# A change to a kernel

A Trainium2 kernel in raw Bass for eight cores. Each change is traced through the code before it is run; then its result is given, and at the end why.

## The inputs

From the reference program:

~~~python
kernel_name = 'mk_cond_resid_d2_seqx_r8_51d876'
~~~

The reference program's inputs, by name, type and shape, before any split over the cores:

~~~text
x: float32 [8, 128, 256]
cond_2048: float32 [8, 256]
L0_cond_Wq: float32 [128, 128]
L0_cond_Wo: float32 [128, 128]
L1_cond_ada_w: float32 [256, 1536]
L1_cond_ada_b: float32 [1536]
L1_cond_qkv_w: float32 [256, 6144]
L1_cond_qkv_b: float32 [6144]
L1_cond_out_w: float32 [2048, 256]
L1_cond_out_b: float32 [256]
L1_cond_ffn_w1: float32 [256, 1024]
L1_cond_ffn_b1: float32 [1024]
L1_cond_ffn_w2: float32 [1024, 256]
L1_cond_ffn_b2: float32 [256]
~~~

## The kernel

This version passes the check below. Parts that the changes do not touch are left out, as marked.

~~~python
from contextlib import ExitStack
import concourse.bass as bass
from concourse import mybir
F32 = mybir.dt.float32
F32R = mybir.dt.float32r
ALU = mybir.AluOpType
ACT = mybir.ActivationFunctionType
AX = mybir.AxisListType
P = 128
CORES = 8
T = 256
D = 128
NH0, DK = 8, 16
NH1, DH = 16, 128
DIM, INNER, MLP = T, NH1 * DH, 4 * T
KT = DIM // P
NEG = 1e30
LN_EPS = 1e-6
HEAD_ROWS = 32
MASK_ROW = DK
MAX_ROW = DK + 1
TILES = 2
TILE_HEADS = NH0 // TILES
HALF_SCALE1 = float(DH) ** -0.25
ROW = 32
ROWS = P // ROW
PAIRS = NH1 // 2
HPG = 4
GROUPS = NH1 // HPG
MB = MLP // P
AT = 4
V_STEPS = (0, 3, 5)
SPLIT_MB = MB - 2
FIRST_BUSY, LN_BUSY = 6, (4, 3)
X_IN, W_REP, ROLES = 0, T, T + TILES * P
FRONT = ROLES + 3
MASK, TEMB, ADA_B, QKV_B, B1 = 0, T, T + 2, T + 14, T + 62
TABLE = T + 70
def row_roles():
    import numpy as np
    t = np.zeros((P, 3), np.float32)
    for j in range(TILE_HEADS):
        o = j * HEAD_ROWS
        t[o:o + DK, 0] = DK ** -0.5
        t[o + MASK_ROW] = NEG, -NEG, 1.0
        t[o + MAX_ROW, 1] = 1.0
    return t
def build_program(nc, front, table, rows, wo_t, ada_w, w_qk, w_v, w_out, w_1, w_2, out):
    ctx = ExitStack()
    with ctx:
        def sb(name, shape, dt=F32):
            return ctx.enter_context(nc.sbuf_tensor(name, shape, dt))
        semaphores = {}
        def s(name):
            if name not in semaphores:
                semaphores[name] = ctx.enter_context(nc.semaphore("s_" + name))
            return semaphores[name]
# ... lines 58 to 67 left out
        ident = sb("ident", [P, P])
        ada = sb("ada", [P, 3, KT, 2 * DIM])
        temb_wide = sb("temb_wide", [P, KT, ROW])
        mod_rows = sb("mod_rows", [P, 2, P])
        gate_rows = sb("gate_rows", [P, 2, P])
        mod = sb("mod", [P, 8])
# ... lines 74 to 77 left out
        moments = sb("moments", [P, 2, 2])
        deviation = sb("deviation", [P, 2])
        rstd = sb("rstd", [P, 2])
# ... lines 81 to 83 left out
        left = sb("left", [P, TILES, T])
        right = sb("right", [P, TILES, T])
        left_max = sb("left_max", [P, TILES, T])
        max_cols = sb("max_cols", [P, TILES, 2, P])
# ... lines 88 to 92 left out
        w1 = exp0[:, 0:4, :, :].rearrange("p h k t -> p (h k t)").rearrange("p (k n) -> p k n", k=KT)
        w2 = exp0[:, 4:8, :, :].rearrange("p h k t -> p (h k t)").rearrange("p (m n) -> p m n", m=MB)
        wqk = sb("wqk", [P, PAIRS, KT, 4, DH])
# ... lines 96 to 105 left out
        x2 = sb("x2", [P, DIM])
        warm = sb("warm", [P, 4])
        xn = sb("xn", [P, DIM])
        x1 = sb("x1", [P, KT, D])
        x2_t = sb("x2_t", [P, KT, D])
        result = sb("result", [P, DIM])
        prob = sb("prob", [P, 2, 2, D])
        prob_t = sb("prob_t", [P, 2, 2 * D])
        at = sb("at", [P, AT, 2, D])
        x_gate = sb("x_gate", [P, DIM])
        x_base = sb("x_base", [P, DIM])
        hidden = sb("hidden", [P, MB, D])
        hidden_h = sb("hidden_h", [P, MB, D], F32R)
        hidden_l = sb("hidden_l", [P, MB, D], F32R)
        banks = [ctx.enter_context(nc.psum_tensor(f"bank{i}", [P, 512], F32)) for i in range(8)]
        bank_z, bank_values, bank_warm = banks[4:6], banks[6], banks[7]
        bank_sums, bank_context, bank_out0 = (banks[0], banks[4]), (banks[1], banks[5]), banks[6]
        bank_rows, bank_mod, bank_gates = (banks[0], banks[3], banks[0]), (banks[1], banks[5]), [banks[i] for i in (3, 4, 5, 7)]
        bank_x1 = banks[4:6]
        bank_qk = banks[0:2]
        bank_v = banks[2]
        bank_s = banks[3:5]
        bank_t, bank_o = (banks[5], banks[0]), banks[7]
        bank_a = [banks[6]] * (PAIRS - 2) + [banks[1], banks[2]]
        bank_x2 = banks[3:5]
        bank_h = [banks[i] for i in (0, 1, 2, 5)]
        bank_f = banks[6]
        def three(pe, dst, ah, al, bh, bl, start, stop):
            pe.matmul(dst, al, bh, start=start, stop=False)
            pe.matmul(dst, ah, bl, start=False, stop=False)
            return pe.matmul(dst, ah, bh, start=False, stop=stop)
        def ln_moments(dve, l, src, ready, count):
            dve.wait_ge(ready, count)
            dve.bn_stats(stats[:, l, :], src).then_inc(s(f"ln_sums{l}"), 1)
            dve.wait_ge(s(f"ln_sums{l}"), 1)
            dve.bn_aggr(moments[:, l, :], stats[:, l, :]).then_inc(s(f"ln_moments{l}"), 1)
        def ln_deviation(act, l):
            if l == 0:
                act.wait_ge(s("epsilon"), 1)
            act.wait_ge(s(f"ln_moments{l}"), 1)
            act.activation(deviation[:, l:l + 1], moments[:, l, 1:2], ACT.Sqrt, bias=epsilon[:, :]).then_inc(s(f"ln_deviation{l}"), 1)
        def ln_normal(dve, l, src):
            dve.wait_ge(s(f"ln_deviation{l}"), 1)
            dve.reciprocal(rstd[:, l:l + 1], deviation[:, l:l + 1]).then_inc(s(f"ln_rstd{l}"), 1)
            dve.wait_ge(s(f"ln_rstd{l}"), 1)
            dve.tensor_scalar(xn[:, :], src, moments[:, l, 0:1], rstd[:, l:l + 1],
                              ALU.subtract, ALU.mult).then_inc(s(f"ln_normal{l}"), 1)
        def ln_turn(pe, l, bank):
            pe.wait_ge(s(f"ln_normal{l}"), 1)
            for k in range(KT):
                pe.transpose(bank[k][:, 0:P], xn[:, k * P:(k + 1) * P], ident[:, :]).then_inc(s(f"ln_turned{l}"), 1)
        def ln_modulate_act(act, l, bank, dst):
            act.wait_ge(s("modulation"), l + 1)
            act.wait_ge(s(f"ln_turned{l}"), 1)
            act.activation(dst[:, 0, :], bank[0][:, 0:P], ACT.Identity, bias=mod[:, 4 * l:4 * l + 1],
                           scale=mod[:, 4 * l + 2:4 * l + 3]).then_inc(s(f"ln_modulated{l}"), 1)
        def ln_modulate_dve(dve, l, bank, dst):
            dve.wait_ge(s("modulation"), l + 1)
            dve.wait_ge(s(f"ln_turned{l}"), 2)
            dve.tensor_scalar(dst[:, 1, :], bank[1][:, 0:P], mod[:, 4 * l + 3:4 * l + 4], mod[:, 4 * l + 1:4 * l + 2],
                              ALU.mult, ALU.add).then_inc(s(f"ln_modulated{l}"), 1)
        blk = ctx.enter_context(nc.Block())
        @blk.sync
        def _(sp):
            def load_ada(part):
                sp.dma_start(ada[:, part, :, :].rearrange("p k n -> p (k n)"), ada_w[part]).then_inc(s(f"ld_ada{part}"), 16)
            def load_qk(p):
                sp.dma_start(wqk[:, p, :, :, :].rearrange("p k w n -> p (k w n)"), w_qk[p])\
                  .then_inc(s(f"ld_qk{p}"), 16)
            def load_chunk(what, g):
                dst = (wv if what == "v" else wo)[:, g, :, :].rearrange("p a n -> p (a n)")
                sp.dma_start(dst, (w_v if what == "v" else w_out)[g]).then_inc(s(f"ld_{what}{g}"), 16)
            sp.dma_start(head[:, :], front).then_inc(s("ld_front"), 16)
            sp.dma_start(tab[:, :], table).then_inc(s("ld_table"), 16)
            sp.wait_ge(s("ld_front"), 16)
            load_ada(0)
            sp.dma_start(w_o[:, :, :, :], wo_t).then_inc(s("ld_w_o"), 16)
            load_qk(0)
            load_ada(1)
            load_qk(1)
            load_chunk("v", 0)
            sp.dma_start(row_b[:, :, :].rearrange("p a n -> p (a n)"), rows).then_inc(s("ld_rows"), 16)
            load_chunk("o", 0)
            load_qk(2)
            load_chunk("v", 1)
            load_qk(3)
            load_chunk("o", 1)
            load_qk(4)
            load_chunk("v", 2)
            load_ada(2)
            sp.wait_ge(s("weighed"), 2)
            sp.wait_ge(s("qk_biased"), 2)
            sp.dma_start(w2.rearrange("p m n -> p (m n)"), w_2).then_inc(s("ld_w2"), 16)
            sp.wait_ge(s("qk_biased"), 3)
            load_qk(5)
            load_chunk("o", 2)
            sp.wait_ge(s("qk_biased"), 4)
            load_qk(6)
            load_chunk("v", 3)
            sp.wait_ge(s("qk_biased"), 5)
            load_qk(7)
            load_chunk("o", 3)
            sp.wait_ge(s("qk_biased"), 6)
            sp.dma_start(w1.rearrange("p k n -> p (k n)"), w_1).then_inc(s("ld_w1"), 16)
            sp.wait_ge(s("result"), 1)
            sp.dma_start(out, result[:, :]).then_inc(s("stored"), 16)
            sp.wait_ge(s("stored"), 16)
        @blk.gpsimd
        def _(pool):
            pool.memset(ident[:, :], 0.0).then_inc(s("zeroed"), 1)
            pool.memset(ones_c[:, :, :], 0.0).then_inc(s("zeroed"), 1)
            pool.wait_ge(s("zeroed"), 2)
            pool.affine_select(out=ident[:, :], in_=ident[:, :], compare_op=ALU.not_equal, fill=1.0, base=0,
                               pattern=[[-1, P]], channel_multiplier=1).then_inc(s("constants"), 1)
            for a in range(2):
                pool.memset(ones_c[:, a, 16 * a:16 * a + 16], 1.0).then_inc(s("constants"), 1)
            pool.memset(max_cols[:, :, :, :], 0.0).then_inc(s("max_columns_zeroed"), 1)
            pool.memset(v_cols[:, :, :, :, :], 0.0).then_inc(s("value_columns_zeroed"), 1)
            pool.memset(epsilon[:, :], LN_EPS).then_inc(s("epsilon"), 1)
            pool.wait_ge(s("ld_table"), 16)
            for l in range(2):
                last = pool.tensor_scalar(mod_b[:, 4 * l:4 * l + 4], tab[:, ADA_B + 6 * l:ADA_B + 6 * l + 4], 1.0, 0.0,
                                          ALU.mult, ALU.add)
            last.then_inc(s("mod_b_copied"), 1)
            pool.wait_ge(s("mod_b_copied"), 1)
            scales = mod_b[:, :].rearrange("p (l i) -> p l i", l=2)[:, :, 2:4]
            pool.tensor_scalar(scales, scales, 1.0, None, ALU.add).then_inc(s("mod_b"), 1)
            pool.tensor_scalar(temb_wide[:, :, :], temb[:, :].unsqueeze(2).to_broadcast([P, KT, ROW]), 1.0, None, ALU.mult)\
                .then_inc(s("temb_wide"), 1)
            pool.tensor_scalar(qk_b[:, :].rearrange("p (h w) -> p w h", w=2),
                               qkv_b[:, 0:2 * NH1].rearrange("p (w h) -> p w h", w=2), HALF_SCALE1, None, ALU.mult)                .then_inc(s("qk_bias"), 1)
            pool.wait_ge(s("ln_modulated0"), KT)
            pool.wait_ge(s("rows_read"), 2)
            pool.tensor_tensor(gate_rows[:, 1, :], gate_rows[:, 0, :], row_b[:, 1, :], ALU.mult).then_inc(s("gate_bias_rows"), 1)
            pool.wait_ge(s("gates"), ROWS)
            for g in range(GROUPS):
                pool.wait_ge(s(f"ld_o{g}"), 16)
                pool.tensor_tensor(wo[:, g, :, :], wo[:, g, :, :],
                                   gate_bc[:, 0, :].unsqueeze(1).to_broadcast([P, HPG, DIM]), ALU.mult)\
                    .then_inc(s("weights_gated"), 1)
            for i in range(SPLIT_MB // 2):
                two = slice(2 * i, 2 * i + 2)
                pool.wait_ge(s("w2_gated"), i + 1)
                pool.tensor_scalar(w2_h[:, two, :], w2[:, two, :], 1.0, 0.0, ALU.mult, ALU.add).then_inc(s("w2_high"), 1)
                pool.wait_ge(s("w2_high"), i + 1)
                pool.tensor_tensor(w2_l[:, two, :], w2[:, two, :], w2_h[:, two, :].bitcast(F32), ALU.subtract)\
                    .then_inc(s("w2_split"), 1)
            pool.wait_ge(s("ln_modulated1"), KT)
            pool.tensor_tensor(x_base[:, :], x_base[:, :], x2[:, :], ALU.add).then_inc(s("x_base"), 1)
        @blk.tensor
        def _(pe):
            def keep_busy(n, bank):
                for _ in range(n):
                    pe.matmul(bank[:, 0:P], ones, ones, start=True, stop=True)
            def queries(g):
                if g == 0:
                    pe.wait_ge(s("ld_front"), 16)
                pe.matmul(bank_z[g][:, 0:T], w_rep[:, g, :], x_in[:, :], start=True, stop=True).then_inc(s("queries"), 1)
            def values():
                for k in range(2):
                    mm = pe.matmul(bank_values[:, k * P:(k + 1) * P], x_in[:, k * P:(k + 1) * P], w_q,
                                   start=True, stop=True)
                mm.then_inc(s("values"), 1)
            def scores_qk(g):
                pe.wait_ge(s("right"), g + 1)
                for k in range(2):
                    for j in range(TILE_HEADS):
                        o = HEAD_ROWS * j
                        if g == 1 and k == 0 and j == 2:
                            pe.wait_ge(s("value_columns"), 1)
                        mm = pe.matmul(banks[TILE_HEADS * g + j][:, k * T:(k + 1) * T],
                                       left[o:o + MAX_ROW, g, k * P:(k + 1) * P], right[o:o + MAX_ROW, g, :],
                                       start=True, stop=True)
                        if k == 1:
                            mm.then_inc(s("scores_q"), 1)
            def max_rows(g):
                pe.wait_ge(s("row_max"), TILE_HEADS * (g + 1))
                if g == 0:
                    pe.wait_ge(s("constants"), 3)
                for k in range(2):
                    mm = pe.transpose(banks[TILE_HEADS * g][:, k * P:(k + 1) * P], max_cols[:, g, k, :], ident[:, :])
                mm.then_inc(s("max_rows"), 1)
            def scores_kq(g):
                pe.wait_ge(s("left_with_max"), g + 1)
                for k in range(2):
                    for j in range(TILE_HEADS):
                        o = HEAD_ROWS * j
                        mm = pe.matmul(banks[TILE_HEADS * g + j][:, k * T:(k + 1) * T],
                                       right[o:o + MAX_ROW + 1, g, k * P:(k + 1) * P],
                                       left_max[o:o + MAX_ROW + 1, g, :], start=True, stop=True)
                        if k == 1:
                            mm.then_inc(s("scores_k"), 1)
            def rows_of(part, last=True):
                if part == 0:
                    pe.wait_ge(s("temb_wide"), 1)
                pe.wait_ge(s(f"ld_ada{part}"), 16)
                for k in range(KT):
                    for j in range(ROWS):
                        mm = pe.matmul(bank_rows[part][ROW * j:ROW * (j + 1), 0:P], temb_wide[:, k, :],
                                       ada[:, part, k, j * P:(j + 1) * P], start=(k == 0), stop=(last and k == KT - 1))
                if last:
                    mm.then_inc(s("rows"), 1)
            def gate_rows_of():
                rows_of(1, last=False)
                pe.wait_ge(s("ld_rows"), 16)
                for j in range(ROWS):
                    mm = pe.matmul(bank_rows[1][ROW * j:ROW * (j + 1), 0:P], ones[ROW * j:ROW * j + 1, 0:ROW],
                                   row_b[ROW * j:ROW * j + 1, 0, :], start=False, stop=True)
                mm.then_inc(s("rows"), 1)
            def turn_modulation(l):
                pe.wait_ge(s("rows_read"), 1 if l == 0 else 3)
                pe.transpose(bank_mod[l][:, 0:P], mod_rows[:, l, :], ident[:, :]).then_inc(s("modulation_turned"), 1)
            def spread():
                pe.wait_ge(s("rows_read"), 2)
                pe.wait_ge(s("gate_bias_rows"), 1)
                for a in range(2):
                    for j in range(ROWS):
                        mm = pe.matmul(bank_gates[j][:, a * P:(a + 1) * P], ones[ROW * j:ROW * j + 1, :],
                                       gate_rows[ROW * j:ROW * j + 1, a, :], start=True, stop=True)
                mm.then_inc(s("spread"), 1)
            def weigh(bank, a, k, columns):
                for half in range(2):
                    for j in range(4):
                        h = 4 * a + j
                        mm = pe.matmul(bank[32 * j:32 * j + 32, 0:P], columns(k, h, half),
                                       exp0[:, h, k, half * P:(half + 1) * P],
                                       start=(k == 0 and half == 0), stop=(k == 1 and half == 1))
                return mm
            def sums(a):
                pe.wait_ge(s("exps"), TILE_HEADS * (a + 1))
                for k in range(2):
                    mm = weigh(bank_sums[a], a, k, lambda k, h, half: ones_c[:, half, :])
                mm.then_inc(s("summed"), 1)
            def context(a):
                for k in range(2):
                    mm = weigh(bank_context[a], a, k, lambda k, h, half: v_cols[:, k, h, half, :])
                mm.then_inc(s("weighed"), 1)
            def add_input():
                pe.wait_ge(s("exps"), NH0 - 1)
                pe.matmul(bank_out0[:, 0:T], ident[:, :], x_in[:, :], start=True, stop=False)
            def project(a):
                pe.wait_ge(s("normalised"), a + 1)
                if a == 0:
                    pe.wait_ge(s("ld_w_o"), 16)
                for half in range(2):
                    mm = pe.matmul(bank_out0[:, half * P:(half + 1) * P], w_o[:, a, half, :], context0[:, a, :],
                                   start=False, stop=(a == 1 and half == 1))
                mm.then_inc(s("projected"), 1)
            def busy_after(h, bank):
                pe.wait_ge(s("row_max"), h)
                keep_busy(2, bank)
            keep_busy(FIRST_BUSY, bank_warm)
            for g in range(TILES):
                queries(g)
            values()
            keep_busy(1, bank_warm)
            scores_qk(0)
            scores_qk(1)
            for h in range(TILE_HEADS - 1):
                busy_after(h + 1, banks[h])
            max_rows(0)
            keep_busy(2, banks[1])
            scores_kq(0)
            for h in range(TILE_HEADS + 1, NH0 - 1):
                busy_after(h + 1, banks[h])
            max_rows(1)
            keep_busy(2, banks[5])
            scores_kq(1)
            sums(0)
            context(0)
            add_input()
            sums(1)
            context(1)
            project(0)
            project(1)
            rows_of(0)
            gate_rows_of()
            turn_modulation(0)
            keep_busy(2, bank_warm)
            ln_turn(pe, 0, bank_x1)
            keep_busy(2, bank_warm)
            def project_qk(p):
                pe.wait_ge(s(f"ld_qk{p}"), 16)
                if p >= 2:
                    pe.wait_ge(s("qk_biased"), p - 1)
                for w in range(4):
                    for k in range(KT):
                        mm = pe.matmul(bank_qk[p % 2][:, w * D:(w + 1) * D], wqk[:, p, k, w, :], x1[:, k, :],
                                       start=(k == 0), stop=(k == KT - 1))
                mm.then_inc(s("qk_products"), 1)
            def project_v(g):
                pe.wait_ge(s(f"ld_v{g}"), 16)
                if g:
                    pe.wait_ge(s("v_read"), g)
                for k in range(KT):
                    mm = pe.matmul(bank_v[:, :], x1[:, k, :], wv[:, g, k, :], start=(k == 0), stop=(k == KT - 1))
                mm.then_inc(s("v_products"), 1)
            def scores(p):
                if p >= 2:
                    pe.wait_ge(s("exps1"), p - 1)
                pe.wait_ge(s("qk_biased"), p + 1)
                if p == 0:
                    pe.wait_ge(s("residuals"), ROWS)
                for a in range(2):
                    mm = pe.matmul(bank_s[p % 2][:, a * D:(a + 1) * D], qk[:, p % 2, 2 * a, :], qk[:, p % 2, 2 * a + 1, :],
                                   start=True, stop=True)
                mm.then_inc(s("scores"), 1)
            def turn(p):
                pe.wait_ge(s("probs"), p + 1)
                if 1 <= p < PAIRS - 1:
                    pe.wait_ge(s("probs_t"), p)
                for a in range(2):
                    mm = pe.transpose(bank_t[p // (PAIRS - 1)][:, a * D:(a + 1) * D], prob[:, p % 2, a, :], ident[:, :])
                mm.then_inc(s("probs_turned"), 1)
            def attend(p):
                pe.wait_ge(s("probs_t"), p + 1)
                pe.wait_ge(s("v_read"), p // 2 + 1)
                if p == 0:
                    pe.wait_ge(s("layer0_kept"), 1)
                if 0 < p < PAIRS - 2:
                    pe.wait_ge(s("attention"), p)
                for a in range(2):
                    j = 2 * (p % 2) + a
                    mm = pe.matmul(bank_a[p][:, a * D:(a + 1) * D], v_sb[:, (p // 2) % 2, j * DH:(j + 1) * DH],
                                   prob_t[:, p % 2, a * D:(a + 1) * D], start=True, stop=True)
                mm.then_inc(s("attended"), 1)
            def out_project(p):
                pe.wait_ge(s("attention"), p + 1)
                if p % 2 == 0:
                    pe.wait_ge(s("weights_gated"), p // 2 + 1)
                for a in range(2):
                    mm = pe.matmul(bank_o[:, 0:DIM], at[:, p % AT, a, :], wo[:, p // 2, 2 * (p % 2) + a, :],
                                   start=(p == 0 and a == 0), stop=(p == PAIRS - 1 and a == 1))
                mm.then_inc(s("out_products"), 1)
            pe.wait_ge(s("ln_modulated0"), KT)
            project_qk(0)
            project_qk(1)
            spread()
            project_v(0)
            scores(0)
            scores(1)
            for p in range(PAIRS - 2):
                project_qk(p + 2)
                turn(p)
                if p in V_STEPS:
# ... lines 451 to 463 left out
            out_project(PAIRS - 1)
            rows_of(2)
            turn_modulation(1)
            keep_busy(LN_BUSY[0], bank_h[1])
            ln_turn(pe, 1, bank_x2)
            keep_busy(LN_BUSY[1], bank_h[1])
            def ffn_in(m):
                if m == 0:
                    pe.wait_ge(s("ln_modulated1"), KT)
                    pe.wait_ge(s("ld_w1"), 16)
                if m >= len(bank_h):
                    pe.wait_ge(s("hidden"), m - len(bank_h) + 1)
                for k in range(KT):
                    mm = pe.matmul(bank_h[m % len(bank_h)][:, 0:D], w1[:, k, m * P:(m + 1) * P], x2_t[:, k, :],
                                   start=(k == 0), stop=(k == KT - 1))
                mm.then_inc(s("hidden_products"), 1)
            def ffn_out(m):
                start, stop = m == 0, m == MB - 1
                if m < SPLIT_MB:
                    pe.wait_ge(s("w2_split"), m // 2 + 1)
                    pe.wait_ge(s("hidden_low"), m + 1)
                    three(pe, bank_f[:, 0:DIM], hidden_h[:, m, :], hidden_l[:, m, :], w2_h[:, m, :], w2_l[:, m, :],
                          start, stop)
                else:
                    pe.wait_ge(s("w2_gated"), m // 2 + 1)
                    pe.wait_ge(s("hidden"), m + 1)
                    mm = pe.matmul(bank_f[:, 0:DIM], hidden[:, m, :], w2[:, m, :], start=start, stop=stop)
                if m == MB - 1:
                    mm.then_inc(s("ffn_products"), 1)
            for m in range(3):
                ffn_in(m)
            for m in range(MB):
                if m + 3 < MB:
                    ffn_in(m + 3)
                ffn_out(m)
        @blk.scalar
        def _(act):
            act.activation(warm[:, 0:1], ones[:, 0:1], ACT.Exp)
            for g in range(TILES):
                act.wait_ge(s("left"), g + 1)
                act.activation(right[:, g, :], left[:, g, :], ACT.Identity, bias=role[:, 1:2], scale=role[:, 0:1])\
                   .then_inc(s("right"), 1)
            def exponentials(h):
                act.wait_ge(s("scores_k"), h + 1)
                act.activation(exp0[:, h, :, :].rearrange("p k t -> p (k t)"), banks[h][:, :], ACT.Exp)\
                   .then_inc(s("exps"), 1)
            def value_columns():
                act.wait_ge(s("values"), 1)
                act.wait_ge(s("value_columns_zeroed"), 1)
                v = bank_values[:, 0:2 * P].rearrange("p (k h e) -> p k h e", k=2, h=NH0)
                for half in range(2):
                    for k in range(2):
                        last = act.activation(v_cols[:, k, :, half, 16 * half:16 * half + 16], v[:, k, :, :], ACT.Copy)
                last.then_inc(s("value_columns"), 1)
            value_columns()
            for h in range(NH0):
                exponentials(h)
            def read_rows(part, dst):
                act.wait_ge(s("rows"), part + 1)
                act.activation(dst, bank_rows[part][:, 0:P], ACT.Copy).then_inc(s("rows_read"), 1)
            act.activation(warm[:, 2:3], ones[:, 0:1], ACT.Sqrt)
            read_rows(0, mod_rows[:, 0, :])
            ln_deviation(act, 0)
            ln_modulate_act(act, 0, bank_x1, x1)
            read_rows(1, gate_rows[:, 0, :])
            act.activation(warm[:, 0:1], ones[:, 0:1], ACT.Exp)
            act.activation(xm[:, :], bank_out0[:, 0:T], ACT.Copy).then_inc(s("layer0_kept"), 1)
            act.wait_ge(s("spread"), 1)
            for j in range(ROWS):
                act.activation(gate_bc[:, j // 2, j % 2 * P:(j % 2 + 1) * P], bank_gates[j][:, 0:P], ACT.Copy)\
                   .then_inc(s("gates"), 1)
            def softmax_exp(p):
                act.wait_ge(s("row_max1"), p + 1)
                if p >= 2:
                    act.wait_ge(s("probs_turned"), p - 1)
                    act.wait_ge(s("inverse_sums1"), p - 1)
                for a in range(2):
                    last = act.activation(prob[:, p % 2, a, :], bank_s[p % 2][:, a * D:(a + 1) * D], ACT.Exp,
                                          bias=nmax1[:, p % 2, a:a + 1], scale=1.0, accum_out=sum1[:, p % 2, a:a + 1])
                last.then_inc(s("exps1"), 1)
            def values_out(g):
                act.wait_ge(s("v_products"), g + 1)
                if g >= 2:
                    act.wait_ge(s("attended"), 2 * (g - 1))
                act.activation(v_sb[:, g % 2, :], bank_v[:, :], ACT.Copy).then_inc(s("v_read"), 1)
            def probs_out(p):
                act.wait_ge(s("probs_turned"), p + 1)
                if p >= 2:
                    act.wait_ge(s("attended"), p - 1)
                act.activation(prob_t[:, p % 2, :], bank_t[p // (PAIRS - 1)][:, 0:2 * D], ACT.Copy).then_inc(s("probs_t"), 1)
# ... lines 554 to 562 left out
                softmax_exp(p + 2)
            probs_out(PAIRS - 1)
            act.activation(warm[:, 3:4], ones[:, 0:1], ACT.Sqrt)
            read_rows(2, mod_rows[:, 1, :])
            ln_deviation(act, 1)
            act.activation(warm[:, 1:2], nmax1[:, 0, 0:1], ACT.Gelu)
            ln_modulate_act(act, 1, bank_x2, x2_t)
            for m in range(MB):
                act.wait_ge(s("hidden_products"), m + 1)
                act.activation(hidden[:, m, :], bank_h[m % len(bank_h)][:, 0:D], ACT.Gelu,
                               bias=tab[:, B1 + m:B1 + m + 1], scale=1.0).then_inc(s("hidden"), 1)
        @blk.vector
        def _(dve):
            def left_operand(g):
                dve.wait_ge(s("queries"), g + 1)
                dve.scalar_tensor_tensor(left[:, g, :], bank_z[g][:, 0:T], role[:, 2:3], mask_bc[:, :], ALU.add, ALU.mult)\
                   .then_inc(s("left"), 1)
            def row_max(h):
                g, j = divmod(h, TILE_HEADS)
                if h == 0:
                    dve.wait_ge(s("max_columns_zeroed"), 1)
                dve.wait_ge(s("scores_q"), h + 1)
                dve.tensor_reduce(max_cols[:, g, :, HEAD_ROWS * j + MAX_ROW],
                                  banks[h][:, :].rearrange("p (k t) -> p k t", k=2), AX.X, ALU.max, negate=True)\
                   .then_inc(s("row_max"), 1)
            def left_with_max(g):
                dve.wait_ge(s("max_rows"), g + 1)
                dve.tensor_tensor(left_max[:, g, :], banks[TILE_HEADS * g][:, 0:T], left[:, g, :], ALU.add)\
                   .then_inc(s("left_with_max"), 1)
            def divide(a):
                dve.wait_ge(s("summed"), a + 1)
                dve.reciprocal(inv_sum0[:, a, :], bank_sums[a][:, 0:P]).then_inc(s("inverse_sums"), 1)
                dve.wait_ge(s("inverse_sums"), a + 1)
                dve.wait_ge(s("weighed"), a + 1)
                dve.tensor_tensor(context0[:, a, :], bank_context[a][:, 0:P], inv_sum0[:, a, :], ALU.mult)\
                   .then_inc(s("normalised"), 1)
            def modulation(l):
                dve.wait_ge(s("modulation_turned"), l + 1)
                if l == 0:
                    dve.wait_ge(s("mod_b"), 1)
                dve.tensor_tensor(mod[:, 4 * l:4 * l + 4], bank_mod[l][:, 0:P].rearrange("p (j r) -> p j r", j=ROWS)[:, :, 0],
                                  mod_b[:, 4 * l:4 * l + 4], ALU.add).then_inc(s("modulation"), 1)
            dve.wait_ge(s("ld_table"), 16)
            for g in range(TILES):
                left_operand(g)
            for h in range(TILE_HEADS + 1):
                row_max(h)
            left_with_max(0)
            for h in range(TILE_HEADS + 1, NH0):
                row_max(h)
            left_with_max(1)
            divide(0)
            divide(1)
            ln_moments(dve, 0, bank_out0[:, 0:T], s("projected"), 2)
            ln_normal(dve, 0, bank_out0[:, 0:T])
            modulation(0)
            ln_modulate_dve(dve, 0, bank_x1, x1)
            def qk_biased(p):
                dve.wait_ge(s("qk_products"), p + 1)
                if p >= 2:
                    dve.wait_ge(s("scores"), p - 1)
                if p == 0:
                    dve.wait_ge(s("qk_bias"), 1)
                dve.scalar_tensor_tensor(qk[:, p % 2, :, :], bank_qk[p % 2][:, :].rearrange("p (w n) -> p w n", w=4), HALF_SCALE1,
                                         qk_b[:, 4 * p:4 * p + 4].unsqueeze(2).to_broadcast([P, 4, D]), ALU.mult, ALU.add)                   .then_inc(s("qk_biased"), 1)
            def softmax_max(p):
                dve.wait_ge(s("scores"), p + 1)
                if p >= 2:
                    dve.wait_ge(s("exps1"), p - 1)
                dve.tensor_reduce(nmax1[:, p % 2, :], bank_s[p % 2][:, 0:2 * D].rearrange("p (a t) -> p a t", a=2),
                                  AX.X, ALU.max, negate=True).then_inc(s("row_max1"), 1)
            def softmax_divide(p):
                dve.wait_ge(s("exps1"), p + 1)
                dve.reciprocal(inv1[:, p % 2, :], sum1[:, p % 2, :]).then_inc(s("inverse_sums1"), 1)
                dve.wait_ge(s("inverse_sums1"), p + 1)
                dve.tensor_tensor(prob[:, p % 2, :, :], prob[:, p % 2, :, :],
                                  inv1[:, p % 2, :].unsqueeze(2).to_broadcast([P, 2, D]), ALU.mult)\
                   .then_inc(s("probs"), 1)
            def attention_biased(p):
                dve.wait_ge(s("attended"), p + 1)
                if p >= AT:
                    dve.wait_ge(s("out_products"), p - AT + 1)
                dve.tensor_tensor(at[:, p % AT, :, :], bank_a[p][:, 0:2 * D].rearrange("p (a n) -> p a n", a=2),
                                  qkv_b[:, 2 * NH1 + 2 * p:2 * NH1 + 2 * p + 2].unsqueeze(2).to_broadcast([P, 2, D]),
                                  ALU.add).then_inc(s("attention"), 1)
            def gate_w2(i):
                if i == 0:
                    dve.wait_ge(s("ld_w2"), 16)
                two = slice(2 * i, 2 * i + 2)
                dve.tensor_tensor(w2[:, two, :], w2[:, two, :], gate_bc[:, 1, :].unsqueeze(1).to_broadcast([P, 2, DIM]),
                                  ALU.mult).then_inc(s("w2_gated"), 1)
            def residuals():
                dve.wait_ge(s("layer0_kept"), 1)
                for j in range(ROWS):
                    half = slice(j % 2 * P, (j % 2 + 1) * P)
                    dve.wait_ge(s("gates"), j + 1)
                    dve.tensor_tensor((x_gate if j < 2 else x_base)[:, half], bank_gates[j][:, P:2 * P], xm[:, half], ALU.add)\
                       .then_inc(s("residuals"), 1)
# ... lines 661 to 668 left out
            for p in range(PAIRS - 2):
                if p:
                    qk_biased(p + 2)
                if 1 <= p <= MB // 2:
                    gate_w2(p - 1)
                softmax_max(p + 2)
                attention_biased(p)
                softmax_divide(p + 2)
            attention_biased(PAIRS - 2)
            attention_biased(PAIRS - 1)
            dve.wait_ge(s("out_products"), PAIRS)
            dve.tensor_tensor(x2[:, :], bank_o[:, 0:DIM], x_gate[:, :], ALU.add).then_inc(s("attention_out"), 1)
            ln_moments(dve, 1, x2[:, :], s("attention_out"), 1)
            ln_normal(dve, 1, x2[:, :])
            modulation(1)
            ln_modulate_dve(dve, 1, bank_x2, x2_t)
            for m in range(SPLIT_MB):
                dve.wait_ge(s("hidden"), m + 1)
                dve.tensor_copy(hidden_h[:, m, :], hidden[:, m, :]).then_inc(s("hidden_high"), 1)
                dve.wait_ge(s("hidden_high"), m + 1)
                dve.tensor_tensor(hidden_l[:, m, :], hidden[:, m, :], hidden_h[:, m, :].bitcast(F32), ALU.subtract)\
                   .then_inc(s("hidden_low"), 1)
            dve.wait_ge(s("ffn_products"), 1)
            dve.wait_ge(s("x_base"), 1)
            dve.tensor_tensor(result[:, :], bank_f[:, 0:DIM], x_base[:, :], ALU.add).then_inc(s("result"), 1)
def lay_out(inputs):
    import numpy as np
# ... lines 696 to 701 left out
    for half in range(2):
# ... lines 703 to 728 left out
def kernel(**inputs):
# ... lines 730 to 734 left out
    aps = {n: nc.dram_tensor(n + "_dram", a.shape, mybir.dt.from_np(a.dtype), kind="ExternalInput").ap()
           for n, a in cores[0].items()}
    aps["out"] = nc.dram_tensor("out_dram", (D, DIM), F32, kind="ExternalOutput").ap()
# ... lines 738 to 742 left out
~~~

## The check

Each version is built for the chip and then run in the instruction-level simulator with its race detector on. The run must end, and the outputs must be finite and agree with the reference within bounds. A version can fail by a data race, a semaphore race, a deadlock, NaN or inf, wrong values, a read of memory that it has not written, or a refusal by the build. The simulator fills memory that was never written with NaN and refuses most reads of bytes that still belong to an earlier tile.

## Change 1, to the kernel above

~~~diff
--- before.py
+++ after.py
@@ -21,6 +21,7 @@
 MAX_ROW = DK + 1
 TILES = 2
 TILE_HEADS = NH0 // TILES
+SETS = (0, 4), (4, 2), (6, 2)
 HALF_SCALE1 = float(DH) ** -0.25
 ROW = 32
 ROWS = P // ROW
@@ -118,9 +119,10 @@
         hidden_h = sb("hidden_h", [P, MB, D], F32R)
         hidden_l = sb("hidden_l", [P, MB, D], F32R)
         banks = [ctx.enter_context(nc.psum_tensor(f"bank{i}", [P, 512], F32)) for i in range(8)]
+        bank_maxima = (banks[0], banks[4], banks[7])
         bank_z, bank_values, bank_warm = banks[4:6], banks[6], banks[7]
         bank_sums, bank_context, bank_out0 = (banks[0], banks[4]), (banks[1], banks[5]), banks[6]
-        bank_rows, bank_mod, bank_gates = (banks[0], banks[3], banks[0]), (banks[1], banks[5]), [banks[i] for i in (3, 4, 5, 7)]
+        bank_rows, bank_mod, bank_gates = (banks[6], banks[3], banks[0]), (banks[2], banks[5]), [banks[i] for i in (3, 4, 5, 7)]
         bank_x1 = banks[4:6]
         bank_qk = banks[0:2]
         bank_v = banks[2]
@@ -148,22 +150,24 @@
             dve.wait_ge(s(f"ln_deviation{l}"), 1)
             dve.reciprocal(rstd[:, l:l + 1], deviation[:, l:l + 1]).then_inc(s(f"ln_rstd{l}"), 1)
             dve.wait_ge(s(f"ln_rstd{l}"), 1)
-            dve.tensor_scalar(xn[:, :], src, moments[:, l, 0:1], rstd[:, l:l + 1],
-                              ALU.subtract, ALU.mult).then_inc(s(f"ln_normal{l}"), 1)
+            for k in range(KT):
+                half = slice(k * P, (k + 1) * P)
+                dve.tensor_scalar(xn[:, half], src[:, half], moments[:, l, 0:1], rstd[:, l:l + 1],
+                                  ALU.subtract, ALU.mult).then_inc(s(f"ln_normal{l}"), 1)
         def ln_turn(pe, l, bank):
-            pe.wait_ge(s(f"ln_normal{l}"), 1)
             for k in range(KT):
+                pe.wait_ge(s(f"ln_normal{l}"), k + 1)
                 pe.transpose(bank[k][:, 0:P], xn[:, k * P:(k + 1) * P], ident[:, :]).then_inc(s(f"ln_turned{l}"), 1)
-        def ln_modulate_act(act, l, bank, dst):
+        def ln_modulate_act(act, l, k, bank, dst):
             act.wait_ge(s("modulation"), l + 1)
-            act.wait_ge(s(f"ln_turned{l}"), 1)
-            act.activation(dst[:, 0, :], bank[0][:, 0:P], ACT.Identity, bias=mod[:, 4 * l:4 * l + 1],
-                           scale=mod[:, 4 * l + 2:4 * l + 3]).then_inc(s(f"ln_modulated{l}"), 1)
-        def ln_modulate_dve(dve, l, bank, dst):
+            act.wait_ge(s(f"ln_turned{l}"), k + 1)
+            act.activation(dst[:, k, :], bank[k][:, 0:P], ACT.Identity, bias=mod[:, 4 * l + k:4 * l + k + 1],
+                           scale=mod[:, 4 * l + 2 + k:4 * l + 3 + k]).then_inc(s(f"ln_modulated{l}_{k}"), 1)
+        def ln_modulate_dve(dve, l, k, bank, dst):
             dve.wait_ge(s("modulation"), l + 1)
-            dve.wait_ge(s(f"ln_turned{l}"), 2)
-            dve.tensor_scalar(dst[:, 1, :], bank[1][:, 0:P], mod[:, 4 * l + 3:4 * l + 4], mod[:, 4 * l + 1:4 * l + 2],
-                              ALU.mult, ALU.add).then_inc(s(f"ln_modulated{l}"), 1)
+            dve.wait_ge(s(f"ln_turned{l}"), k + 1)
+            dve.tensor_scalar(dst[:, k, :], bank[k][:, 0:P], mod[:, 4 * l + 2 + k:4 * l + 3 + k], mod[:, 4 * l + k:4 * l + k + 1],
+                              ALU.mult, ALU.add).then_inc(s(f"ln_modulated{l}_{k}"), 1)
         blk = ctx.enter_context(nc.Block())
         @blk.sync
         def _(sp):
@@ -234,7 +238,7 @@
                 .then_inc(s("temb_wide"), 1)
             pool.tensor_scalar(qk_b[:, :].rearrange("p (h w) -> p w h", w=2),
                                qkv_b[:, 0:2 * NH1].rearrange("p (w h) -> p w h", w=2), HALF_SCALE1, None, ALU.mult)                .then_inc(s("qk_bias"), 1)
-            pool.wait_ge(s("ln_modulated0"), KT)
+            pool.wait_ge(s("ln_modulated0_1"), 1)
             pool.wait_ge(s("rows_read"), 2)
             pool.tensor_tensor(gate_rows[:, 1, :], gate_rows[:, 0, :], row_b[:, 1, :], ALU.mult).then_inc(s("gate_bias_rows"), 1)
             pool.wait_ge(s("gates"), ROWS)
@@ -250,7 +254,7 @@
                 pool.wait_ge(s("w2_high"), i + 1)
                 pool.tensor_tensor(w2_l[:, two, :], w2[:, two, :], w2_h[:, two, :].bitcast(F32), ALU.subtract)\
                     .then_inc(s("w2_split"), 1)
-            pool.wait_ge(s("ln_modulated1"), KT)
+            pool.wait_ge(s("ln_modulated1_0"), 1)
             pool.tensor_tensor(x_base[:, :], x_base[:, :], x2[:, :], ALU.add).then_inc(s("x_base"), 1)
         @blk.tensor
         def _(pe):
@@ -268,35 +272,46 @@
                 mm.then_inc(s("values"), 1)
             def scores_qk(g):
                 pe.wait_ge(s("right"), g + 1)
-                for k in range(2):
-                    for j in range(TILE_HEADS):
-                        o = HEAD_ROWS * j
-                        if g == 1 and k == 0 and j == 2:
-                            pe.wait_ge(s("value_columns"), 1)
-                        mm = pe.matmul(banks[TILE_HEADS * g + j][:, k * T:(k + 1) * T],
-                                       left[o:o + MAX_ROW, g, k * P:(k + 1) * P], right[o:o + MAX_ROW, g, :],
-                                       start=True, stop=True)
-                        if k == 1:
-                            mm.then_inc(s("scores_q"), 1)
-            def max_rows(g):
-                pe.wait_ge(s("row_max"), TILE_HEADS * (g + 1))
-                if g == 0:
+                for two in ((0, 1), (2, 3)):
+                    if g == 1 and two[0] == 2:
+                        pe.wait_ge(s("value_columns"), 1)
+                    for k in range(2):
+                        for j in two:
+                            o = HEAD_ROWS * j
+                            mm = pe.matmul(banks[TILE_HEADS * g + j][:, k * T:(k + 1) * T],
+                                           left[o:o + MAX_ROW, g, k * P:(k + 1) * P], right[o:o + MAX_ROW, g, :],
+                                           start=True, stop=True)
+                            if k == 1:
+                                mm.then_inc(s("scores_q"), 1)
+            def max_rows(i):
+                first, n = SETS[i]
+                g, o = first // TILE_HEADS, HEAD_ROWS * (first % TILE_HEADS)
+                m = HEAD_ROWS * n
+                pe.wait_ge(s("row_max"), first + n)
+                if i == 0:
                     pe.wait_ge(s("constants"), 3)
                 for k in range(2):
-                    mm = pe.transpose(banks[TILE_HEADS * g][:, k * P:(k + 1) * P], max_cols[:, g, k, :], ident[:, :])
+                    mm = pe.matmul(bank_maxima[i][o:o + m, k * P:(k + 1) * P], max_cols[:, g, k, o:o + m], ident[:, :],
+                                   start=True, stop=True)
                 mm.then_inc(s("max_rows"), 1)
-            def scores_kq(g):
-                pe.wait_ge(s("left_with_max"), g + 1)
-                for k in range(2):
-                    for j in range(TILE_HEADS):
-                        o = HEAD_ROWS * j
-                        mm = pe.matmul(banks[TILE_HEADS * g + j][:, k * T:(k + 1) * T],
-                                       right[o:o + MAX_ROW + 1, g, k * P:(k + 1) * P],
-                                       left_max[o:o + MAX_ROW + 1, g, :], start=True, stop=True)
-                        if k == 1:
-                            mm.then_inc(s("scores_k"), 1)
+            def scores_kq(i):
+                first, n = SETS[i]
+                pe.wait_ge(s("left_with_max"), i + 1)
+                if i == 2:
+                    pe.wait_ge(s("rows_read"), 1)
+                for two in range(first, first + n, 2):
+                    for k in range(2):
+                        for h in range(two, two + 2):
+                            g, j = divmod(h, TILE_HEADS)
+                            o = HEAD_ROWS * j
+                            mm = pe.matmul(banks[h][:, k * T:(k + 1) * T],
+                                           right[o:o + MAX_ROW + 1, g, k * P:(k + 1) * P],
+                                           left_max[o:o + MAX_ROW + 1, g, :], start=True, stop=True)
+                            if k == 1:
+                                mm.then_inc(s("scores_k"), 1)
             def rows_of(part, last=True):
                 if part == 0:
+                    pe.wait_ge(s("row_max"), NH0 - 1)
                     pe.wait_ge(s("temb_wide"), 1)
                 pe.wait_ge(s(f"ld_ada{part}"), 16)
                 for k in range(KT):
@@ -366,21 +381,25 @@
             max_rows(0)
             keep_busy(2, banks[1])
             scores_kq(0)
-            for h in range(TILE_HEADS + 1, NH0 - 1):
+            for h in range(TILE_HEADS, TILE_HEADS + 2):
                 busy_after(h + 1, banks[h])
-            max_rows(1)
-            keep_busy(2, banks[5])
-            scores_kq(1)
+                if h == 5:
+                    max_rows(1)
+                    scores_kq(1)
+            rows_of(0)
+            max_rows(2)
+            pe.wait_ge(s("exps"), 1)
+            keep_busy(2, banks[0])
+            scores_kq(2)
             sums(0)
             context(0)
+            turn_modulation(0)
             add_input()
             sums(1)
             context(1)
             project(0)
             project(1)
-            rows_of(0)
             gate_rows_of()
-            turn_modulation(0)
             keep_busy(2, bank_warm)
             ln_turn(pe, 0, bank_x1)
             keep_busy(2, bank_warm)
@@ -392,6 +411,14 @@
                     for k in range(KT):
                         mm = pe.matmul(bank_qk[p % 2][:, w * D:(w + 1) * D], wqk[:, p, k, w, :], x1[:, k, :],
                                        start=(k == 0), stop=(k == KT - 1))
+                mm.then_inc(s("qk_products"), 1)
+            def project_first_qk():
+                pe.wait_ge(s("ld_qk0"), 16)
+                for k in range(KT):
+                    pe.wait_ge(s(f"ln_modulated0_{k}"), 1)
+                    for w in range(4):
+                        mm = pe.matmul(bank_qk[0][:, w * D:(w + 1) * D], wqk[:, 0, k, w, :], x1[:, k, :],
+                                       start=(k == 0 and w == 0), stop=(k == KT - 1 and w == 3))
                 mm.then_inc(s("qk_products"), 1)
             def project_v(g):
                 pe.wait_ge(s(f"ld_v{g}"), 16)
@@ -437,8 +464,7 @@
                     mm = pe.matmul(bank_o[:, 0:DIM], at[:, p % AT, a, :], wo[:, p // 2, 2 * (p % 2) + a, :],
                                    start=(p == 0 and a == 0), stop=(p == PAIRS - 1 and a == 1))
                 mm.then_inc(s("out_products"), 1)
-            pe.wait_ge(s("ln_modulated0"), KT)
-            project_qk(0)
+            project_first_qk()
             project_qk(1)
             spread()
             project_v(0)
@@ -467,10 +493,16 @@
             keep_busy(LN_BUSY[0], bank_h[1])
             ln_turn(pe, 1, bank_x2)
             keep_busy(LN_BUSY[1], bank_h[1])
+            def first_ffn_in():
+                pe.wait_ge(s("ld_w1"), 16)
+                for k in range(KT):
+                    pe.wait_ge(s(f"ln_modulated1_{k}"), 1)
+                    for m in range(len(bank_h)):
+                        mm = pe.matmul(bank_h[m][:, 0:D], w1[:, k, m * P:(m + 1) * P], x2_t[:, k, :],
+                                       start=(k == 0), stop=(k == KT - 1))
+                        if k == KT - 1:
+                            mm.then_inc(s("hidden_products"), 1)
             def ffn_in(m):
-                if m == 0:
-                    pe.wait_ge(s("ln_modulated1"), KT)
-                    pe.wait_ge(s("ld_w1"), 16)
                 if m >= len(bank_h):
                     pe.wait_ge(s("hidden"), m - len(bank_h) + 1)
                 for k in range(KT):
@@ -490,11 +522,10 @@
                     mm = pe.matmul(bank_f[:, 0:DIM], hidden[:, m, :], w2[:, m, :], start=start, stop=stop)
                 if m == MB - 1:
                     mm.then_inc(s("ffn_products"), 1)
-            for m in range(3):
-                ffn_in(m)
+            first_ffn_in()
             for m in range(MB):
-                if m + 3 < MB:
-                    ffn_in(m + 3)
+                if 0 < m <= MB - len(bank_h):
+                    ffn_in(m + len(bank_h) - 1)
                 ffn_out(m)
         @blk.scalar
         def _(act):
@@ -516,17 +547,19 @@
                         last = act.activation(v_cols[:, k, :, half, 16 * half:16 * half + 16], v[:, k, :, :], ACT.Copy)
                 last.then_inc(s("value_columns"), 1)
             value_columns()
-            for h in range(NH0):
-                exponentials(h)
             def read_rows(part, dst):
                 act.wait_ge(s("rows"), part + 1)
                 act.activation(dst, bank_rows[part][:, 0:P], ACT.Copy).then_inc(s("rows_read"), 1)
+            for h in range(NH0):
+                exponentials(h)
+                if h == 2:
+                    read_rows(0, mod_rows[:, 0, :])
             act.activation(warm[:, 2:3], ones[:, 0:1], ACT.Sqrt)
-            read_rows(0, mod_rows[:, 0, :])
             ln_deviation(act, 0)
-            ln_modulate_act(act, 0, bank_x1, x1)
+            ln_modulate_act(act, 0, 0, bank_x1, x1)
             read_rows(1, gate_rows[:, 0, :])
             act.activation(warm[:, 0:1], ones[:, 0:1], ACT.Exp)
+            act.wait_ge(s("ln_normal0"), KT)
             act.activation(xm[:, :], bank_out0[:, 0:T], ACT.Copy).then_inc(s("layer0_kept"), 1)
             act.wait_ge(s("spread"), 1)
             for j in range(ROWS):
@@ -566,7 +599,7 @@
             read_rows(2, mod_rows[:, 1, :])
             ln_deviation(act, 1)
             act.activation(warm[:, 1:2], nmax1[:, 0, 0:1], ACT.Gelu)
-            ln_modulate_act(act, 1, bank_x2, x2_t)
+            ln_modulate_act(act, 1, 1, bank_x2, x2_t)
             for m in range(MB):
                 act.wait_ge(s("hidden_products"), m + 1)
                 act.activation(hidden[:, m, :], bank_h[m % len(bank_h)][:, 0:D], ACT.Gelu,
@@ -585,9 +618,12 @@
                 dve.tensor_reduce(max_cols[:, g, :, HEAD_ROWS * j + MAX_ROW],
                                   banks[h][:, :].rearrange("p (k t) -> p k t", k=2), AX.X, ALU.max, negate=True)\
                    .then_inc(s("row_max"), 1)
-            def left_with_max(g):
-                dve.wait_ge(s("max_rows"), g + 1)
-                dve.tensor_tensor(left_max[:, g, :], banks[TILE_HEADS * g][:, 0:T], left[:, g, :], ALU.add)\
+            def left_with_max(i):
+                first, n = SETS[i]
+                g, o = first // TILE_HEADS, HEAD_ROWS * (first % TILE_HEADS)
+                m = HEAD_ROWS * n
+                dve.wait_ge(s("max_rows"), i + 1)
+                dve.tensor_tensor(left_max[o:o + m, g, :], bank_maxima[i][o:o + m, 0:T], left[o:o + m, g, :], ALU.add)\
                    .then_inc(s("left_with_max"), 1)
             def divide(a):
                 dve.wait_ge(s("summed"), a + 1)
@@ -608,15 +644,17 @@
             for h in range(TILE_HEADS + 1):
                 row_max(h)
             left_with_max(0)
-            for h in range(TILE_HEADS + 1, NH0):
+            for h in range(TILE_HEADS + 1, NH0 - 1):
                 row_max(h)
             left_with_max(1)
+            row_max(NH0 - 1)
+            left_with_max(2)
             divide(0)
+            modulation(0)
             divide(1)
             ln_moments(dve, 0, bank_out0[:, 0:T], s("projected"), 2)
-            ln_normal(dve, 0, bank_out0[:, 0:T])
-            modulation(0)
-            ln_modulate_dve(dve, 0, bank_x1, x1)
+            ln_normal(dve, 0, bank_out0)
+            ln_modulate_dve(dve, 0, 1, bank_x1, x1)
             def qk_biased(p):
                 dve.wait_ge(s("qk_products"), p + 1)
                 if p >= 2:
@@ -679,9 +717,9 @@
             dve.wait_ge(s("out_products"), PAIRS)
             dve.tensor_tensor(x2[:, :], bank_o[:, 0:DIM], x_gate[:, :], ALU.add).then_inc(s("attention_out"), 1)
             ln_moments(dve, 1, x2[:, :], s("attention_out"), 1)
-            ln_normal(dve, 1, x2[:, :])
             modulation(1)
-            ln_modulate_dve(dve, 1, bank_x2, x2_t)
+            ln_normal(dve, 1, x2)
+            ln_modulate_dve(dve, 1, 0, bank_x2, x2_t)
             for m in range(SPLIT_MB):
                 dve.wait_ge(s("hidden"), m + 1)
                 dve.tensor_copy(hidden_h[:, m, :], hidden[:, m, :]).then_inc(s("hidden_high"), 1)
~~~

### Trace

1. The diff, hunk by hunk.
- `SETS = (0, 4), (4, 2), (6, 2)` groups heads as (first, count).
- `bank_maxima` is banks 0, 4, 7. `bank_rows[0]` moves from bank 0 to 6, `bank_mod[0]` from bank 1 to 2.
- `ln_normal` writes `xn` in halves with two increments; `ln_turn` waits `k + 1`; the modulate helpers take `k` and use `ln_modulated{l}_{k}`.
- Pool waits become `ln_modulated0_1` and `ln_modulated1_0`.
- `scores_qk` goes by pairs; `max_rows`, `scores_kq` and `left_with_max` go by set; `rows_of(0)` also waits `row_max` 7.
- PE order: `rows_of(0)` and `turn_modulation(0)` move up; `project_first_qk` and `first_ffn_in` are new.
- ACT reads rows 0 after head 2, takes k=1 in layer 1, and waits `ln_normal0` before `xm`.
- DVE: three `left_with_max`, `modulation(0)` between the divides, `modulation(1)` before `ln_normal(1)`.

2. Does the pair order of `scores_qk` break counts or banks? Pairs (0,1), (2,3) increment `scores_q` in head order 1 to 8, and `row_max(h)` waits `h + 1`. Banks 4 and 5 (`bank_z`) are free because `right` 2 follows `left` 2. Bank 6 (`bank_values`) is first overwritten at `two[0] == 2`, after `value_columns`. Row tile j writes only its own bank, so no two row tiles share a bank. Closed.

3. Set 0. `max_rows(0)` waits `row_max` 4 and writes bank 0; all of heads 0 to 3 are read. DVE runs `row_max(0..4)`, then `left_with_max(0)` over partitions 0:128. `scores_kq(0)` waits `left_with_max` 1 and rewrites banks 0 to 3. `row_max(4)` needs only `scores_q` 5, already issued earlier. Closed.

4. Set 1: o=0, m=64. PE waits `row_max` 5 to fill bank 4, 6 to fill bank 5, then `max_rows(1)` writes `banks[4][0:64, 0:256]`. DVE reaches `left_with_max(1)` after `row_max(6)`, which needs `scores_q` 7, already issued. `max_cols[:, 1, k, 0:64]` excludes column 81, which `row_max(6)` writes meanwhile. `scores_kq(1)` reads `left_max` rows 0:18 and 32:50, within 0:64. No cycle.

5. Set 2: o=64, m=64. The wait `row_max` 8 means heads 6 and 7 are read before bank 7 is overwritten. DVE reaches `row_max(7)` after `left_with_max(1)`, whose `max_rows` 2 precedes it on PE. `left_with_max(2)` writes partitions 64:128; `scores_kq(2)` reads rows 64:82 and 96:114. DVE writes 64:128 after waiting `max_rows` 3, whose increment follows `scores_kq(1)` on PE, so the reads of rows up to 49 are done; the partitions are disjoint as well.

6. Are the partial-partition operands legal? The matmul output starts at 64 with M=64, contraction on all 128 rows; the Trainium skill's tensor-engine page allows output starts of 0/32/64/96 for column tiles. The DVE add has one PSUM and one SBUF input, both at 64, so the two-SBUF-input quadrant hazard does not arise. The identity product yields the transpose; `max_cols` was zeroed before `row_max(0)`, so there is no NaN times zero.

7. Bank 6 as the row bank. `rows_of(0)` waits `row_max` 7, so head 6's first scores are consumed. ACT runs `exponentials(0..2)`, then `read_rows(0)` on `rows` 1. `scores_kq(2)` waits `rows_read` 1 before rewriting bank 6. Could this deadlock? ACT needs `scores_k` 3 from set 0, already issued; PE needs `temb_wide` and `ld_ada0`, neither gated by the softmax. Closed.

8. `keep_busy(2, banks[0])` after `exps` 1: exponential 0 has read bank 0. `sums(0)` waits `exps` 4, so banks 0 to 3 are read; `turn_modulation(0)` then writes bank 2 after `rows_read` 1. DVE reads it between divides and waits `mod_b`. PE asks nothing of DVE until `project(0)`, which waits `normalised` 1 from `divide(0)`. `project(1)` waits for `divide(1)`, which follows `modulation(0)`, already served. `add_input` waits `exps` 7, after head 6's read. `project_v(0)` rewrites bank 2 only after `ln_modulated0_1`, which DVE raises after `modulation(0)`.

9. Layer norm 0. Each half of `xn` has its own count, and `rstd` is awaited. PE writes banks 4, 5 while DVE reads bank 6. ACT's copy of bank 6 waits `ln_normal0` 2, so no ACT and DVE reads overlap there. ACT takes bank 4 on `ln_turned0` 1, DVE bank 5 on 2. Indices: k=1 uses scale `mod[:, 3:4]`, shift `mod[:, 1:2]`, as before. ACT waits `modulation` 1. `gate_rows_of` uses bank 3, read by exponential 3; `bank_warm` is free since `sums(1)` waits `exps` 8.

10. `project_first_qk`: only k=0, w=0 has `start`. Do w=1..3 at k=0 add onto stale data? The Trainium skill's PSUM page says the first-matmul flag clears written bits of the whole 2 KiB bank over the written quadrants; M=128 covers all four. So w=1..3 overwrite at k=0 and add at k=1, in disjoint columns. Bank 0 was last read by `divide(0)`. `qk_products` still rises to 1, and `project_qk(0)` is gone. Both halves of `x1` are awaited, so spread's rewrite of banks 4, 5 stays ordered after both modulations.

11. Pool waits. `ln_modulated0_1` with `rows_read` 2 keeps `gate_rows[:, 0, :]` written; `row_b` arrival is implied through PE's `ld_rows`, `rows` 2 and ACT. `ln_modulated1_0` comes from DVE after `attention_out` was awaited, so `x2` is complete; `residuals` was awaited by `scores(0)`, an ancestor of that increment.

12. Layer norm 1. `modulation(1)` needs `modulation_turned` 2: PE after `out_project(7)`, `rows_of(2)` and `rows_read` 3; ACT reads rows before `ln_deviation(1)`. None needs `ln_normal(1)`. DVE takes k=0 from bank 3, ACT k=1 from bank 4; columns 6/4 and 7/5 of `mod` are right.

13. `first_ffn_in`: banks 0, 1, 2, 5. Bank 0 was read by `read_rows(2)`, banks 1, 2 by `attention_biased(6)`, `(7)`, bank 5 by `modulation(1)`, which precedes `ln_modulated1_0`. Starts lie in separate banks, so interleaving is safe. Increments 1 to 4 come at k=1 in m order. The loop then does m=1: `ffn_in(4)` after `hidden` 1; m=4: `ffn_in(7)` after `hidden` 4; total 8. `ffn_out(0)` waits `hidden_low` 1, produced from the first GELU.

14. Left-out lines hold some aliases and allocations, that of `mod_b` among them, and the loop bodies; the moved accesses touch `mod_b` and, among others, `mod_rows`, `ada` and `mod`, these three each with its own printed allocation. Semaphores grow by two names, and splitting `ln_modulated` leaves one incrementing engine each.

15. No fault was met. The riskiest access is the early `rows_of(0)` in bank 6 between the two uses by head 6, closed by `pe.wait_ge(s("row_max"), NH0 - 1)` and `pe.wait_ge(s("rows_read"), 1)`; next is the shared start in `project_first_qk`, closed by the whole-bank clear. The forecast is a pass.

Verdict before the run: it passes the check (chance of passing: 88 in 100).

### Result

The version passed the check. It also gave the right result on a Trainium2 chip.

## Why change 1 passed

A near version failed with a data race:

~~~text
PsumBankConflict: PSUM bank conflict (core 0): Activation READ(bank6) and the earlier DVE READ(bank6) both use PSUM bank 6, partitions 0-31, and nothing orders them: the earlier instruction is DVE instruction #23 and engine Activation is only synchronized with DVE instructions through #22.
[cut]
~~~

From that version to this one:

~~~diff
--- before.py
+++ after.py
@@ -560,4 +560,5 @@
             read_rows(1, gate_rows[:, 0, :])
             act.activation(warm[:, 0:1], ones[:, 0:1], ACT.Exp)
+            act.wait_ge(s("ln_normal0"), KT)
             act.activation(xm[:, :], bank_out0[:, 0:T], ACT.Copy).then_inc(s("layer0_kept"), 1)
             act.wait_ge(s("spread"), 1)
~~~

The weakest place is bank 6 after layer norm 0. Splitting `ln_normal` gives two reads of `bank_out0`, each incrementing `ln_normal0`, and `ln_turn` now sends the first half on at `k + 1`, that is 1. ACT's modulation waits `ln_turned0` 1, so it inherits order only with DVE's first half. `read_rows(1, ...)` adds none, since `gate_rows_of` precedes `ln_turn` on PE. The next ACT access to bank 6 is the copy into `xm`.

The near version differs only by lacking `act.wait_ge(s("ln_normal0"), KT)`. Its message reports an Activation read against DVE #23, with ACT synchronised through #22. Counting DVE compute instructions from 1, #22 and #23 are the two `tensor_scalar` halves. The message does not print these lines, but the count, the bank and the single added line identify the pair: DVE's second half and the copy into `xm`.

The deciding rule is on the Trainium skill's PSUM page: ScalarE and VectorE may not access the same bank and quadrant at once, read against read included. With `KT` equal to 2, the wait covers both halves. The earlier kernel needed no such line: one `tensor_scalar` covered the row, and `ln_turned0` 1 already implied it was complete. The result shows a pass here and a correct run on a chip; no chip run of the near version is shown.

The trace in hindsight. The forecast was right. Step 9 decided it: "ACT's copy of bank 6 waits `ln_normal0` 2, so no ACT and DVE reads overlap there", the exact line whose removal gives the near version's conflict. Step 15 ranked the early `rows_of(0)` in bank 6 and the shared start in `project_first_qk` as riskiest; the near run shows the `xm` copy was a place that breaks when one line goes. The pass settles for this build the partial-partition operands of step 6, the single `start` of step 10 and the interleaving of step 13. Step 14 rested partly on left-out aliases and loop bodies, as it said.

To carry over. When one PSUM read is split into parts that each signal, and a consumer moves on after the first part, check every later access to that bank by another engine, reads included, for a wait on the last part.
